# A change to a kernel

A Trainium2 kernel in Tile for eight cores. Each change is traced through the code before it is run; then its result is given, and at the end why.

## The inputs

From the reference program:

~~~python
kernel_name = 'mk_seq_postln_d1_jaxref_r4_ce4fcf'
_drawn_inputs = setup_float32
def setup_float32(seed: int=0):
    np.random.seed(seed)
    _w = jnp.asarray
    def _L0_attn_setup():
        import jax, jax.numpy as jnp
        import numpy as np
        B, N, D = (2, 512, 256)
        H, FD, HD = (16, 16, 64)
        ENC = 128
        EPS = 1e-12
        RD = 4.0
        RRD = 2.0
        R2 = float(np.sqrt(2.0))
        def taylor_exp(x):
            x2 = (x[..., :, None] * x[..., None, :]).reshape(*x.shape[:-1], FD * FD) / R2
            return jnp.concatenate([jnp.ones_like(x[..., :1]), x / RRD, x2 / RD], axis=-1)
        key = jax.random.key(0)
        ks = jax.random.split(key, 7)
        s = 1.0 / np.sqrt(D)
        x = jax.random.normal(ks[0], (B, N, D), dtype=jnp.float32)
        Wq = jax.random.normal(ks[1], (H * FD, D), dtype=jnp.float32) * s
        Wk = jax.random.normal(ks[2], (H * FD, D), dtype=jnp.float32) * s
        Wv = jax.random.normal(ks[3], (H * HD, D), dtype=jnp.float32) * s
        Wk_enc = jax.random.normal(ks[4], (H * FD, D), dtype=jnp.float32) * s
        Wv_enc = jax.random.normal(ks[5], (H * HD, D), dtype=jnp.float32) * s
        Wout = jax.random.normal(ks[6], (D, H * HD), dtype=jnp.float32) * s
        return {'x': x, 'Wq': Wq, 'Wk': Wk, 'Wv': Wv, 'Wk_enc': Wk_enc, 'Wv_enc': Wv_enc, 'Wout': Wout}
    _L0_attn_in = _L0_attn_setup()
    def _L0_ffn_setup():
        import jax, jax.numpy as jnp
        import numpy as np
        E, H, I = (8, 256, 1024)
        B, S = (4, 512)
        key = jax.random.key(0)
        k0, k1, k2, k3 = jax.random.split(key, 4)
        s = 0.02
        return {'hidden_states': jax.random.normal(k0, (B, S, H), dtype=jnp.float32), 'w1': jax.random.normal(k1, (E, H, I), dtype=jnp.float32) * s, 'b1': jnp.zeros((E, I), dtype=jnp.float32), 'w2': jax.random.normal(k2, (E, I, H), dtype=jnp.float32) * s, 'b2': jnp.zeros((E, H), dtype=jnp.float32), 'wr': jax.random.normal(k3, (H, E), dtype=jnp.float32) * s, 'br': jnp.zeros((E,), dtype=jnp.float32)}
    _L0_ffn_in = _L0_ffn_setup()
    _d = {'L0_attn_x': _L0_attn_in['x'], 'L0_attn_Wq': _L0_attn_in['Wq'], 'L0_attn_Wk': _L0_attn_in['Wk'], 'L0_attn_Wv': _L0_attn_in['Wv'], 'L0_attn_Wk_enc': _L0_attn_in['Wk_enc'], 'L0_attn_Wv_enc': _L0_attn_in['Wv_enc'], 'L0_attn_Wout': _L0_attn_in['Wout'], 'L0_ffn_w1': _L0_ffn_in['w1'], 'L0_ffn_b1': _L0_ffn_in['b1'], 'L0_ffn_w2': _L0_ffn_in['w2'], 'L0_ffn_b2': _L0_ffn_in['b2'], 'L0_ffn_wr': _L0_ffn_in['wr'], 'L0_ffn_br': _L0_ffn_in['br']}
    _x0 = _d['L0_attn_x']
    _d['L0_attn_x'] = jax.random.normal(jax.random.fold_in(jax.random.key(0), 1), (8, 512, 256), dtype=_x0.dtype)
    del _x0
    return _d
def setup_float32(seed=0):
    import zlib
    import numpy as np
    out = dict(_drawn_inputs(seed))
    spreads = {'L0_ffn_b1': (0.0, 0.409), 'L0_ffn_b2': (0.0, 0.1), 'L0_ffn_br': (0.0, 0.1)}
    factors = {}
    for name, (base, spread) in spreads.items():
        noise = np.random.default_rng([zlib.crc32(name.encode()), seed]).standard_normal(out[name].shape)
        drawn = base * np.exp(spread * noise) if base else spread * noise
        out[name] = jnp.asarray(drawn.astype(out[name].dtype))
    for name, factor in factors.items():
        out[name] = (out[name] * factor).astype(out[name].dtype)
    return out
def setup_inputs():
    return {k: jnp.asarray(v).astype(jnp.bfloat16) for k, v in setup_float32(0).items()}
~~~

## The kernel

This version passes the check below.

~~~python
from collections import deque
import concourse.bass as bass
from concourse import mybir
from concourse.masks import make_identity
from concourse.replica_groups import PhysicalAddress, get_dma_mask_from_physical, logical_to_physical_core_id
DT = mybir.dt
AF = mybir.ActivationFunctionType
ALU = mybir.AluOpType
BF = DT.bfloat16
F32 = DT.float32
AX = mybir.AxisListType
P = 128
NT = 4
D = 256
H = 16
HD = 64
E = 8
I = 1024
def input_shard_spec():
    return {"L0_attn_x": (("core_a", "core_b", "hbm"), None, None)}
def kernel(tc, ins, outs):
    nc = tc.nc
    out = outs[0]
    from contextlib import ExitStack
    with ExitStack() as st:
        cp = st.enter_context(tc.tile_pool(name="const", bufs=1))
        wk = st.enter_context(tc.tile_pool(name="work", bufs=2))
        ps = st.enter_context(tc.tile_pool(name="psum", bufs=2, space=bass.MemoryType.PSUM))
        body(tc, nc, ins, out, cp, wk, ps)
def body(tc, nc, ins, out, cp, wk, ps):
    V, S, G, T = nc.vector, nc.scalar, nc.gpsimd, nc.tensor
    x_d = ins["L0_attn_x"]
    g = lambda n: ins["L0_" + n][:]
    def ct(shape, dt, name):
        return cp.tile(shape, dt, name=name)
    uid = [0]
    def psS(dt=F32, shape=None):
        uid[0] += 1
        return ps.tile(shape or [P, 1024], dt, name=f"S{uid[0]}", tag="S", bufs=2)
    def psY(dt=F32, shape=None):
        uid[0] += 1
        return ps.tile(shape or [P, 512], dt, name=f"Y{uid[0]}", tag="Y", bufs=3)
    def psM(dt=F32, shape=None):
        uid[0] += 1
        return ps.tile(shape or [P, 512], dt, name=f"M{uid[0]}", tag="M", bufs=1)
    warm = ct([P, 512], BF, "warm")
    wsc = ct([P, 8], F32, "wsc")
    def keep_warm(n, w=512):
        p_ = psY()
        for _ in range(n):
            T.matmul(p_[:, 0:w], lhsT=warm[:, 0:P], rhs=warm[:, 0:w], start=True, stop=True, skip_group_check=True)
    hm = ct([P, 8], F32, "hm")
    V.memset(hm[:], 1.0)
    G.affine_select(hm[:], hm[:], pattern=[[-16, 8]], compare_op=ALU.is_ge, fill=0.0, base=0, channel_multiplier=1)
    G.affine_select(hm[:], hm[:], pattern=[[16, 8]], compare_op=ALU.is_ge, fill=0.0, base=15, channel_multiplier=-1)
    ident = ct([P, P], BF, "ident")
    make_identity(nc, ident[:])
    ones = ct([P, 512], BF, "ones")
    V.memset(ones[:], 1.0)
    tri = ct([P, P], BF, "tri")
    G.affine_select(tri[:], ones[:, 0:P], pattern=[[1, P]], compare_op=ALU.is_ge, fill=0.0, base=0, channel_multiplier=-1)
    tris = ct([P, P], BF, "tris")
    G.affine_select(tris[:], ones[:, 0:P], pattern=[[1, P]], compare_op=ALU.is_ge, fill=0.0, base=-1, channel_multiplier=-1)
    mhalf = ct([P, 1], F32, "mhalf")
    V.memset(mhalf[:], -0.5)
    iota_h = ct([P, 512], DT.float16, "iota_h")
    G.iota(iota_h[:], pattern=[[1, 512]], base=1, channel_multiplier=0, allow_small_or_imprecise_dtypes=True)
    iota8 = ct([P, E], F32, "iota8")
    V.tensor_scalar(iota8[:], iota_h[:, 0:E], -1.0, None, ALU.add)
    cyc = [0]
    def evac(dst, src):
        cyc[0] += 1
        if cyc[0] % 2:
            V.tensor_copy(dst, src)
        else:
            S.copy(dst, src)
    V.memset(warm[:], 0.0)
    S.activation(wsc[:], warm[:, 0:8], AF.Gelu)
    xT = ct([P, 2, 512], BF, "xT")
    wqT = ct([P, 2, D], BF, "wqT")
    wkT = ct([P, 2, D], BF, "wkT")
    wkeT = ct([P, 2, D], BF, "wkeT")
    wvT = ct([P, 2, 1024], BF, "wvT")
    wveT = ct([P, 2, 1024], BF, "wveT")
    WO = ct([P, 8, 272], BF, "WO")
    for d_, s_ in ((xT, x_d[0]), (wqT, g("attn_Wq")), (wkT, g("attn_Wk")), (wkeT, g("attn_Wk_enc")),
                   (wveT, g("attn_Wv_enc")), (wvT, g("attn_Wv")), (WO[:, :, 0:256], g("attn_Wout"))):
        nc.sync.dma_start_transpose(out=d_[:, :, :], in_=s_)
    wo = ct([P, 2, 1024], BF, "wo")
    nc.sync.dma_start(out=wo[:], in_=g("attn_Wout").rearrange("(t p) d -> p t d", p=P))
    w1 = [ct([P, 2, I], BF, f"w1_{e}") for e in range(E)]
    w2 = [ct([P, 8, D], BF, f"w2_{e}") for e in range(E)]
    for e in range(E):
        nc.sync.dma_start(out=w1[e][:], in_=g("ffn_w1")[e].rearrange("(k p) i -> p k i", p=P))
        nc.sync.dma_start(out=w2[e][:], in_=g("ffn_w2")[e].rearrange("(k p) d -> p k d", p=P))
    wr = ct([P, 2, E], BF, "wr")
    nc.scalar.dma_start(out=wr[:], in_=g("ffn_wr").rearrange("(t p) e -> p t e", p=P))
    br_p = ct([P, E], BF, "br_p")
    G.memset(br_p[:], 0.0)
    nc.scalar.dma_start(out=br_p[0:1, :], in_=g("ffn_br").rearrange("(o e) -> o e", o=1))
    b1_p = ct([P, I], BF, "b1_p")
    G.memset(b1_p[:], 0.0)
    nc.scalar.dma_start(out=b1_p[0:E, :], in_=g("ffn_b1"))
    b2_r = ct([P, E, D], BF, "b2_r")
    G.memset(b2_r[:], 0.0)
    nc.scalar.dma_start(out=b2_r[0:1, :, :], in_=g("ffn_b2").rearrange("(o e) d -> o e d", o=1))
    keep_warm(7)
    qf = ct([P, 2, 512], BF, "qf")
    kT = ct([P, 2, 512], BF, "kT")
    keT = ct([P, 2, P], BF, "keT")
    qm = [wk.tile([P, 8, 512], BF, name=f"qm{t}", tag="big") for t in range(2)]
    for t in range(2):
        for w_, d_, n_ in ((wqT, qf, 512), (wkeT, keT, P), (wkT, kT, 512)):
            p_ = psY()
            for dk in range(2):
                T.matmul(p_[:, 0:n_], lhsT=w_[:, dk, t * P:(t + 1) * P], rhs=xT[:, dk, 0:n_], start=dk == 0, stop=dk == 1)
            evac(d_[:, t, :], p_[:, 0:n_])
        for h in range(8):
            V.tensor_scalar(qm[t][:, h, :], qf[:, t, :], hm[:, h:h + 1], None, ALU.mult)
    vt = [ct([P, H, 65], BF, f"v{m}") for m in range(5)]
    vc = [vt[0]] + [ct([P, H, 65], BF, f"vc{m}") for m in range(1, 4)]
    for m in range(5):
        G.memset(vt[m][:, :, 64:65], 1.0)
        p_ = psS()
        w_ = wveT if m == 0 else wvT
        tt = 0 if m == 0 else m - 1
        for hf in range(2):
            for dk in range(2):
                T.matmul(p_[:, hf * 512:(hf + 1) * 512], lhsT=xT[:, dk, tt * P:(tt + 1) * P],
                         rhs=w_[:, dk, hf * 512:(hf + 1) * 512], start=dk == 0, stop=dk == 1)
        evac(vt[m][:, :, 0:64], p_[:].rearrange("p (h e) -> p h e", e=64))
        if 1 <= m <= 3:
            G.tensor_tensor(vc[m][:], vc[m - 1][:], vt[m][:], ALU.add)
    every = ct([P, 8, NT, D], BF, "every")
    G.memset(every[:], 0.0)
    IW = ct([P, 2, 264], BF, "IW")
    lc = ct([P, 2, E], F32, "lc")
    def wout_prep():
        p_ = psM()
        for k in range(8):
            for dk in range(2):
                T.matmul(p_[:, k * E:(k + 1) * E], lhsT=wo[:, dk, k * P:(k + 1) * P], rhs=wr[:, dk, :], start=dk == 0, stop=dk == 1)
        for dk in range(2):
            T.matmul(p_[:, 64:72], lhsT=ones[:, 0:P], rhs=wr[:, dk, :], start=dk == 0, stop=dk == 1)
        T.matmul(p_[:, 72:80], lhsT=ones[:, 0:P], rhs=br_p[:], start=True, stop=True)
        V.tensor_copy(WO[:, :, 256:264], p_[:, 0:64].rearrange("p (k e) -> p k e", e=E))
        V.tensor_copy(lc[:], p_[:, 64:80].rearrange("p (k e) -> p k e", e=E))
        G.memset(IW[:], 0.0)
        for dk in range(2):
            G.tensor_copy(IW[:, dk, dk * P:(dk + 1) * P], ident[:])
            G.tensor_copy(IW[:, dk, 256:264], wr[:, dk, :])
    b1T = ct([P, 8, E], F32, "b1T")
    def b1_prep():
        p_ = psM()
        for m in range(8):
            T.matmul(p_[:, m * E:(m + 1) * E], lhsT=b1_p[:, m * P:(m + 1) * P], rhs=ident[:, 0:E], start=True, stop=True)
        V.tensor_copy(b1T[:], p_[:, 0:64].rearrange("p (k e) -> p k e", e=E))
    ADD1 = (0, 1)
    yn = [wk.tile([P, 1024], BF, name=f"yn{j}", tag="yn", bufs=2) for j in range(NT)]
    x1 = ct([P, NT, D], F32, "x1")
    x1b = ct([P, NT, D], BF, "x1b")
    oh = ct([P, NT, 2, E], BF, "oh")
    gate = ct([P, NT], F32, "gate")
    dl = ct([P, NT], F32, "dl")
    ORDER = (1, 2, 3, 0)
    fill = deque()
    Atiles = {}
    def do_fill(budget):
        while fill and budget > 0:
            c_, f_ = fill.popleft()
            f_()
            budget -= c_
    def score_unit(j, t, m):
        s_ = psS()
        k_ = keT[:, t, :] if m == 0 else kT[:, t, (m - 1) * P:m * P]
        for q_ in range(2):
            T.matmul(s_[:, q_ * 512:(q_ + 1) * 512], lhsT=k_, rhs=qm[t][:, 4 * q_:4 * q_ + 4, j * P:(j + 1) * P],
                     start=True, stop=True)
        uid[0] += 1
        a_ = wk.tile([P, 8, P], BF, name=f"A{uid[0]}", tag="A", bufs=12)
        S.activation(a_[:], s_[:].rearrange("p (h n) -> p h n", n=P), AF.Square, bias=1.0, scale=0.25)
        if j in ADD1:
            V.tensor_scalar(a_[:], a_[:], 1.0, None, ALU.add)
        if m == j + 1:
            G.affine_select(a_[:], a_[:], pattern=[[0, 8], [1, P]], compare_op=ALU.is_ge, fill=0.0, base=0, channel_multiplier=-1)
        Atiles[(j, t, m)] = a_
    def av_group(j, t, half):
        y_ = psY()
        yv = y_[:, 0:260].rearrange("p (h e) -> p h e", e=65)
        h0 = t * 8 + half * 4
        def consts():
            T.matmul(y_[:, 0:260], lhsT=ones[:, 0:P], rhs=vc[j][:, h0:h0 + 4, :], start=True, stop=False, skip_group_check=True)
            T.matmul(y_[:, 0:260], lhsT=tri[:], rhs=vt[j + 1][:, h0:h0 + 4, :], start=False, stop=False, skip_group_check=True)
        if j not in ADD1:
            fill.append((230, consts))
        def head(i_):
            def f():
                for m in range(j + 2):
                    T.matmul(yv[:, i_, :], lhsT=Atiles[(j, t, m)][:, half * 4 + i_, :], rhs=vt[m][:, h0 + i_, :],
                             start=j in ADD1 and m == 0, stop=m == j + 1, skip_group_check=True)
            return f
        for i_ in range(4):
            fill.append((30 * (j + 2), head(i_)))
        def norm():
            z_ = wk.tile([P, 4], F32, name=f"z{j}_{t}_{half}", tag="z", bufs=4)
            V.tensor_scalar(z_[:], yv[:, :, 64], 2e-12, None, ALU.add)
            V.reciprocal(z_[:], z_[:])
            V.tensor_tensor(yn[j][:, h0 * 64:(h0 + 4) * 64].rearrange("p (h e) -> p h e", e=64), yv[:, :, 0:64],
                            z_[:].unsqueeze(2).broadcast_to([P, 4, 64]), ALU.mult)
        fill.append((0, norm))
    def post(j):
        yT = wk.tile([P, 8, P], BF, name=f"yT{j}", tag="yT", bufs=2)
        def tr():
            t_ = psM(BF, [P, 1024])
            for k in range(8):
                T.transpose(t_[:, k * P:(k + 1) * P], yn[j][:, k * P:(k + 1) * P], ident[:])
            V.tensor_copy(yT[:], t_[:].rearrange("p (a b) -> p a b", b=P))
        fill.append((450, tr))
        def proj():
            r_ = psM()
            for dk in range(2):
                T.matmul(r_[:, 0:264], lhsT=xT[:, dk, j * P:(j + 1) * P], rhs=IW[:, dk, :], start=dk == 0, stop=False)
            for k in range(8):
                T.matmul(r_[:, 0:264], lhsT=yT[:, k, :], rhs=WO[:, k, 0:264], start=False, stop=k == 7)
            st_ = wk.tile([P, 6], F32, name=f"st{j}", tag="st", bufs=2)
            mv = wk.tile([P, 2], F32, name=f"mv{j}", tag="mv", bufs=2)
            rs = wk.tile([P, 1], F32, name=f"rs{j}", tag="rs", bufs=2)
            V.bn_stats(st_[:], r_[:, 0:256])
            V.bn_aggr(mv[:], st_[:])
            V.tensor_scalar(rs[:], mv[:, 1:2], 1e-5, None, ALU.add)
            G.tensor_tensor(rs[:], rs[:], mhalf[:], ALU.pow)
            lg = wk.tile([P, E], F32, name=f"lg{j}", tag="lg", bufs=2)
            l2 = wk.tile([P, E], F32, name=f"l2{j}", tag="l2", bufs=2)
            V.tensor_scalar(l2[:], lc[:, 0, :], mv[:, 0:1], None, ALU.mult)
            V.tensor_tensor(lg[:], r_[:, 256:264], l2[:], ALU.subtract)
            V.scalar_tensor_tensor(lg[:], lg[:], rs[:, 0:1], lc[:, 1, :], ALU.mult, ALU.add)
            mx = wk.tile([P, 8], F32, name=f"mx{j}", tag="mx", bufs=2)
            mi = wk.tile([P, 8], DT.uint32, name=f"mi{j}", tag="mi", bufs=2)
            ef = wk.tile([P, 1], F32, name=f"ef{j}", tag="ef", bufs=2)
            V.max(mx[:], lg[:])
            V.max_index(mi[:], mx[:], lg[:])
            V.tensor_copy(ef[:], mi[:, 0:1])
            V.tensor_scalar(oh[:, j, 0, :], iota8[:], ef[:, 0:1], None, ALU.is_equal)
            V.tensor_scalar(oh[:, j, 1, :], iota8[:], ef[:, 0:1], None, ALU.is_gt)
            V.tensor_scalar(x1b[:, j, :], r_[:, 0:256], mv[:, 0:1], rs[:, 0:1], ALU.subtract, ALU.mult)
            V.tensor_scalar(x1[:, j, :], r_[:, 0:256], mv[:, 0:1], rs[:, 0:1], ALU.subtract, ALU.mult)
            V.tensor_tensor(dl[:, j:j + 1], mx[:, 0:1], mx[:, 1:2], ALU.subtract)
        fill.append((1100, proj))
    for j in ORDER:
        for t in range(2):
            for m in range(j + 2):
                score_unit(j, t, m)
                do_fill(500)
            for half in range(2):
                av_group(j, t, half)
        post(j)
        if j == 1:
            wout_prep()
            b1_prep()
    do_fill(1e9)
    keep_warm(8)
    rk = psY()
    cn = psM()
    z32 = warm[:, 0:32]
    T.matmul(rk[:, 0:32], lhsT=ones[:, 0:P], rhs=z32, start=True, stop=False, skip_group_check=True)
    for jj in range(NT):
        j = ORDER[jj]
        T.matmul(cn[:, 0:16], lhsT=ones[:, 0:P], rhs=oh[:, j, :, :], start=jj == 0, stop=jj == NT - 1)
        T.matmul(rk[:, j * E:(j + 1) * E], lhsT=tris[:], rhs=oh[:, j, 0, :], start=False, stop=False, skip_group_check=True)
        for k in range(jj + 1, NT):
            T.matmul(rk[:, ORDER[k] * E:(ORDER[k] + 1) * E], lhsT=ones[:, 0:P], rhs=oh[:, j, 0, :], start=False,
                     stop=jj == NT - 1, skip_group_check=True)
    meta = ct([1, 16], DT.int32, "meta")
    cnf = ct([P, 8], F32, "cnf")
    val = ct([P, NT, E], F32, "val")
    V.tensor_scalar(meta[:, 0:8], cn[0:1, 0:8], 1.0, None, ALU.max)
    V.scalar_tensor_tensor(val[:], rk[:, 0:32].rearrange("p (j e) -> p j e", e=E), 1.0, oh[:, :, 0, :], ALU.add, ALU.mult)
    V.tensor_copy(meta[:, 8:16], cn[0:1, 8:16])
    V.tensor_copy(cnf[:], cn[:, 8:16])
    def setup(eng, specs):
        r = [eng.alloc_register(f"cnt{i_}_{str(eng.engine)[-4:]}") for i_ in range(E)]
        eng.load(r, meta[0:1, 0:E])
        c = [eng.snap(x_, min_val=1, max_val=512) for x_ in r]
        regs = [eng.alloc_register(f"cst{i_}_{str(eng.engine)[-4:]}") for i_ in range(3)]
        for r_, v_ in zip(regs, (1, 512, 2)):
            eng.reg_mov(r_, v_)
        one, w_, two = (eng.snap(r_, min_val=v_, max_val=v_) for r_, v_ in zip(regs, (1, 512, 2)))
        out_ = []
        for si, second in enumerate(specs):
            d2 = (w_, two) if second else (one, one)
            sh = [eng.shape_register(si * E + e) for e in range(E)]
            for h_ in range(2):
                eng.move_shape(sh[4 * h_:4 * h_ + 4], [[(one, c[4 * h_ + e]), d2, (one, one), (one, one)] for e in range(4)])
            out_.append(sh)
        return out_
    (sh_pe,) = setup(T, [False])
    sh_v1, sh_v2 = setup(V, [False, True])
    (sh_a,) = setup(S, [False])
    ro = [V.alloc_register(f"off{i_}") for i_ in range(E)]
    V.load(ro, meta[0:1, E:2 * E])
    o_dve = [V.snap(x_, min_val=0, max_val=512) for x_ in ro]
    def at(shape, name):
        return wk.tile(shape, BF, name=name, tag="A", bufs=12)
    keep_warm(4)
    xes, hts = {}, {}
    pt2 = [at([P, 2, 512], f"PT{s}") for s in range(2)]
    PT = [pt2[s // 2][:, s % 2] for s in range(NT)]
    ysT = ct([P, 2, 1024], BF, "ysT")
    yes = [at([P, 2, 512], f"ye{i_}") for i_ in range(2)]
    pm2 = [at([P, 2, 512], f"Pm{j}") for j in range(2)]
    Pm = [pm2[j // 2][:, j % 2] for j in range(NT)]
    for y_ in yes:
        G.memset(y_[:], 0.0)
    sl8 = ct([P, NT, E], F32, "sl8")
    slot = ct([P, NT], F32, "slot")
    gt = ct([P, NT], F32, "gt")
    def disp(e):
        pe_ = wk.tile([P, NT, 512], BF, name=f"pe{e}", tag="pe", bufs=2)
        s_ = psS(F32, [P, 2, 512])
        for j in range(NT):
            V.tensor_scalar(pe_[:, j, :].shape_from_register(sh_v1[e]), iota_h[:].shape_from_register(sh_v1[e]),
                            val[:, j, e:e + 1], None, ALU.is_equal)
        for k in range(2):
            for j in range(NT):
                T.matmul(s_[:, k, :].shape_from_register(sh_pe[e]), lhsT=x1b[:, j, k * P:(k + 1) * P],
                         rhs=pe_[:, j, :].shape_from_register(sh_pe[e]), start=j == 0, stop=j == NT - 1)
        xe = wk.tile([P, 2, 512], BF, name=f"xe{e}", tag="xe", bufs=2)
        V.tensor_copy(xe[:].shape_from_register(sh_v2[e]), s_[:].shape_from_register(sh_v2[e]))
        xes[e] = xe
    def up(e):
        ht = wk.tile([P, 8, 512], BF, name=f"ht{e}", tag="big", bufs=2)
        hts[e] = ht
        for mp in range(4):
            s_ = psS(F32, [P, 2, 512])
            for mm in range(2):
                m = mp * 2 + mm
                o_ = s_[:, mm, :]
                for k in range(2):
                    T.matmul(o_.shape_from_register(sh_pe[e]), lhsT=w1[e][:, k, m * P:(m + 1) * P],
                             rhs=xes[e][:, k, :].shape_from_register(sh_pe[e]), start=k == 0, stop=k == 1)
                S.activation(ht[:, m, :].shape_from_register(sh_a[e]), o_.shape_from_register(sh_a[e]), AF.Gelu,
                             bias=b1T[:, m, e:e + 1])
    def down(e):
        ye = yes[e % 2]
        for m2 in range(2):
            p_ = psY()
            o_ = p_[:].shape_from_register(sh_pe[e])
            T.matmul(o_, lhsT=b2_r[:, e, m2 * P:(m2 + 1) * P], rhs=ones[:].shape_from_register(sh_pe[e]), start=True, stop=False)
            for k in range(8):
                T.matmul(o_, lhsT=w2[e][:, k, m2 * P:(m2 + 1) * P], rhs=hts[e][:, k, :].shape_from_register(sh_pe[e]),
                         start=False, stop=k == 7)
            V.tensor_copy(ye[:, m2, :].shape_from_register(sh_v1[e]), p_[:].shape_from_register(sh_v1[e]))
        V.tensor_copy(ysT[:, :, bass.ds(o_dve[e], 512)], ye[:])
    def slots():
        V.tensor_tensor(sl8[:], oh[:, :, 0, :], cnf[:].unsqueeze(1).broadcast_to([P, NT, E]), ALU.mult)
        V.tensor_tensor(sl8[:], sl8[:], val[:], ALU.add)
        V.tensor_reduce(slot[:], sl8[:], AX.X, ALU.add)
        for j in range(NT):
            V.tensor_scalar(Pm[j], iota_h[:], slot[:, j:j + 1], None, ALU.is_equal)
        S.activation(gt[:], dl[:], AF.Tanh, scale=0.5)
        V.tensor_scalar(gate[:], gt[:], 0.5, 0.5, ALU.mult, ALU.add)
    def pt_build(s):
        t_ = psM(BF, [P, 1024])
        for j in range(NT):
            T.transpose(t_[:, j * P:(j + 1) * P], Pm[j][:, s * P:(s + 1) * P], ident[:])
        V.tensor_copy(PT[s], t_[:, 0:512])
    disp(0)
    for e in range(E):
        up(e)
        if e + 1 < E:
            disp(e + 1)
        if e == 1:
            slots()
        if 2 <= e < 2 + NT:
            pt_build(e - 2)
        if e:
            down(e - 1)
    down(E - 1)
    ys = at([P, NT, D], "ys")
    for s in range(NT):
        t_ = psY(BF, [P, 1024])
        for dk in range(2):
            T.transpose(t_[:, dk * P:(dk + 1) * P], ysT[:, dk, s * P:(s + 1) * P], ident[:])
        V.tensor_copy(ys[:, s, :], t_[:, 0:256])
    mine = at([P, NT, D], "mine")
    for j in range(NT):
        p_ = psY()
        for s in range(NT):
            T.matmul(p_[:, 0:256], lhsT=PT[s][:, j * P:(j + 1) * P], rhs=ys[:, s, :], start=s == 0, stop=s == NT - 1)
        x2 = wk.tile([P, D], F32, name=f"x2{j}", tag="x2", bufs=2)
        V.scalar_tensor_tensor(x2[:], p_[:, 0:256], gate[:, j:j + 1], x1[:, j, :], ALU.mult, ALU.add)
        st_ = wk.tile([P, 6], F32, name=f"st2{j}", tag="st", bufs=2)
        mv = wk.tile([P, 2], F32, name=f"mv2{j}", tag="mv", bufs=2)
        rs = wk.tile([P, 1], F32, name=f"rs2{j}", tag="rs", bufs=2)
        V.bn_stats(st_[:], x2[:])
        V.bn_aggr(mv[:], st_[:])
        V.tensor_scalar(rs[:], mv[:, 1:2], 1e-5, None, ALU.add)
        G.tensor_tensor(rs[:], rs[:], mhalf[:], ALU.pow)
        V.tensor_scalar(mine[:, j, :], x2[:], mv[:, 0:1], rs[:, 0:1], ALU.subtract, ALU.mult)
    gather(tc, nc, out, mine, every)
def gather(tc, nc, out, mine, every):
    def engines(src, dst):
        mask = get_dma_mask_from_physical(src, dst)
        return mask, bin(mask).count("1")
    with tc.collective(replica_groups=[list(range(8))], shared_outs=[every[:]], sems=NT) as cc:
        for arm in tc.SwitchCoreId([mybir.EngineType.Pool]):
            rank = arm.logical % 8
            base = arm.logical - rank
            phys = [logical_to_physical_core_id(base + r, arm.node_id_4) for r in range(8)]
            root = PhysicalAddress.from_phys(phys[0], node_id=arm.node_id_4)
            if not rank:
                cc.wait_entry_barrier(synchronizes=[])
            for j in range(NT):
                if rank:
                    cc.remote_dma(every[:, rank, j, :], mine[:, j, :], remote_sem=cc.sems[j], pid=root.pnc,
                                  routing_id=root.rid, dma_engine_mask=engines(phys[rank], phys[0])[0])
                else:
                    cc.wait_inc(cc.sems[j], sum(engines(phys[r], phys[0])[1] for r in range(1, 8)),
                                acquire=[every[:, 1:8, j, :]])
    for j in range(NT):
        nc.scalar.dma_start(out=out[0, j * P:(j + 1) * P, :], in_=mine[:, j, :])
        nc.sync.dma_start(out=out[1:8, j * P:(j + 1) * P, :].rearrange("r p d -> p r d"), in_=every[:, 1:8, j, :])
~~~

## The check

Each version is built for the chip and then run in the instruction-level simulator with its race detector on. The run must end, and the outputs must be finite and agree with the reference within bounds. A version can fail by a data race, a semaphore race, a deadlock, NaN or inf, wrong values, a read of memory that it has not written, or a refusal by the build. The simulator fills memory that was never written with NaN and refuses most reads of bytes that still belong to an earlier tile. Tile gives a tile its slot at its first write; tiles of one tag take their slots in the order in which the code first writes them, while other ready work may be reordered; a deadlock over slots is found when the kernel is built. The race detector takes semaphore waits and drains, with what follows from them, as order. Queue order serves between TensorE's matmuls and transposes, except in the row-tile case below; on another engine it does not order a compute instruction's write after an earlier compute instruction's read, whatever the distance. It also counts as data races, when nothing orders them, two engines on one PSUM bank and 32-partition quadrant, reads included; two matmuls from different row tiles of one tiling mode into one bank and quadrant; and two Pool instructions in which different Q7 cores both read or both write the same 16 partitions, the cores being counted from each operand's start partition. A wait on an engine's compute instruction covers its earlier compute instructions. Most reads of SBUF or PSUM bytes last written under another tensor's name are refused, padding included.

## Change 1, to the kernel above

~~~diff
--- before.py
+++ after.py
@@ -25,9 +25,14 @@
     with ExitStack() as st:
         cp = st.enter_context(tc.tile_pool(name="const", bufs=1))
         wk = st.enter_context(tc.tile_pool(name="work", bufs=2))
-        ps = st.enter_context(tc.tile_pool(name="psum", bufs=2, space=bass.MemoryType.PSUM))
-        body(tc, nc, ins, out, cp, wk, ps)
-def body(tc, nc, ins, out, cp, wk, ps):
+        body(tc, nc, ins, out, cp, wk)
+def body(tc, nc, ins, out, cp, wk):
+    with tc.manual_schedule(engines={mybir.EngineType.PE, mybir.EngineType.Activation, mybir.EngineType.DVE}):
+        with tc.tile_pool(name="psum", bufs=1, space=bass.MemoryType.PSUM) as ps:
+            ctx = attention(tc, nc, ins, cp, wk, ps)
+        with tc.tile_pool(name="psum2", bufs=1, space=bass.MemoryType.PSUM) as ps:
+            ffn(tc, nc, out, cp, wk, ps, **ctx)
+def attention(tc, nc, ins, cp, wk, ps):
     V, S, G, T = nc.vector, nc.scalar, nc.gpsimd, nc.tensor
     x_d = ins["L0_attn_x"]
     g = lambda n: ins["L0_" + n][:]
@@ -49,6 +54,7 @@
         p_ = psY()
         for _ in range(n):
             T.matmul(p_[:, 0:w], lhsT=warm[:, 0:P], rhs=warm[:, 0:w], start=True, stop=True, skip_group_check=True)
+    V.memset(warm[:], 0.0)
     hm = ct([P, 8], F32, "hm")
     V.memset(hm[:], 1.0)
     G.affine_select(hm[:], hm[:], pattern=[[-16, 8]], compare_op=ALU.is_ge, fill=0.0, base=0, channel_multiplier=1)
@@ -57,8 +63,6 @@
     make_identity(nc, ident[:])
     ones = ct([P, 512], BF, "ones")
     V.memset(ones[:], 1.0)
-    tri = ct([P, P], BF, "tri")
-    G.affine_select(tri[:], ones[:, 0:P], pattern=[[1, P]], compare_op=ALU.is_ge, fill=0.0, base=0, channel_multiplier=-1)
     tris = ct([P, P], BF, "tris")
     G.affine_select(tris[:], ones[:, 0:P], pattern=[[1, P]], compare_op=ALU.is_ge, fill=0.0, base=-1, channel_multiplier=-1)
     mhalf = ct([P, 1], F32, "mhalf")
@@ -66,15 +70,6 @@
     iota_h = ct([P, 512], DT.float16, "iota_h")
     G.iota(iota_h[:], pattern=[[1, 512]], base=1, channel_multiplier=0, allow_small_or_imprecise_dtypes=True)
     iota8 = ct([P, E], F32, "iota8")
-    V.tensor_scalar(iota8[:], iota_h[:, 0:E], -1.0, None, ALU.add)
-    cyc = [0]
-    def evac(dst, src):
-        cyc[0] += 1
-        if cyc[0] % 2:
-            V.tensor_copy(dst, src)
-        else:
-            S.copy(dst, src)
-    V.memset(warm[:], 0.0)
     S.activation(wsc[:], warm[:, 0:8], AF.Gelu)
     xT = ct([P, 2, 512], BF, "xT")
     wqT = ct([P, 2, D], BF, "wqT")
@@ -109,28 +104,35 @@
     kT = ct([P, 2, 512], BF, "kT")
     keT = ct([P, 2, P], BF, "keT")
     qm = [wk.tile([P, 8, 512], BF, name=f"qm{t}", tag="big") for t in range(2)]
-    for t in range(2):
-        for w_, d_, n_ in ((wqT, qf, 512), (wkeT, keT, P), (wkT, kT, 512)):
-            p_ = psY()
-            for dk in range(2):
-                T.matmul(p_[:, 0:n_], lhsT=w_[:, dk, t * P:(t + 1) * P], rhs=xT[:, dk, 0:n_], start=dk == 0, stop=dk == 1)
-            evac(d_[:, t, :], p_[:, 0:n_])
+    def proj_qk(w_, t, n_):
+        p_ = psY()
+        for dk in range(2):
+            T.matmul(p_[:, 0:n_], lhsT=w_[:, dk, t * P:(t + 1) * P], rhs=xT[:, dk, 0:n_], start=dk == 0, stop=dk == 1)
+        return p_[:, 0:n_]
+    def mask_q(t):
         for h in range(8):
             V.tensor_scalar(qm[t][:, h, :], qf[:, t, :], hm[:, h:h + 1], None, ALU.mult)
+    qp = [proj_qk(wqT, t, 512) for t in range(2)]
+    V.tensor_copy(qf[:, 0, :], qp[0])
+    S.copy(qf[:, 1, :], qp[1])
+    mask_q(0)
+    for t in range(2):
+        S.copy(kT[:, t, :], proj_qk(wkT, t, 512))
+    for t in range(2):
+        S.copy(keT[:, t, :], proj_qk(wkeT, t, P))
+    V.tensor_scalar(iota8[:], iota_h[:, 0:E], -1.0, None, ALU.add)
     vt = [ct([P, H, 65], BF, f"v{m}") for m in range(5)]
-    vc = [vt[0]] + [ct([P, H, 65], BF, f"vc{m}") for m in range(1, 4)]
     for m in range(5):
         G.memset(vt[m][:, :, 64:65], 1.0)
-        p_ = psS()
-        w_ = wveT if m == 0 else wvT
-        tt = 0 if m == 0 else m - 1
-        for hf in range(2):
+    def v_half(m, hf):
+        def f():
+            p_ = psY()
+            w_, tt = (wveT, 0) if m == 0 else (wvT, m - 1)
             for dk in range(2):
-                T.matmul(p_[:, hf * 512:(hf + 1) * 512], lhsT=xT[:, dk, tt * P:(tt + 1) * P],
-                         rhs=w_[:, dk, hf * 512:(hf + 1) * 512], start=dk == 0, stop=dk == 1)
-        evac(vt[m][:, :, 0:64], p_[:].rearrange("p (h e) -> p h e", e=64))
-        if 1 <= m <= 3:
-            G.tensor_tensor(vc[m][:], vc[m - 1][:], vt[m][:], ALU.add)
+                T.matmul(p_[:], lhsT=xT[:, dk, tt * P:(tt + 1) * P], rhs=w_[:, dk, hf * 512:(hf + 1) * 512],
+                         start=dk == 0, stop=dk == 1)
+            S.copy(vt[m][:, 8 * hf:8 * hf + 8, 0:64], p_[:].rearrange("p (h e) -> p h e", e=64))
+        return f
     every = ct([P, 8, NT, D], BF, "every")
     G.memset(every[:], 0.0)
     IW = ct([P, 2, 264], BF, "IW")
@@ -145,17 +147,16 @@
         T.matmul(p_[:, 72:80], lhsT=ones[:, 0:P], rhs=br_p[:], start=True, stop=True)
         V.tensor_copy(WO[:, :, 256:264], p_[:, 0:64].rearrange("p (k e) -> p k e", e=E))
         V.tensor_copy(lc[:], p_[:, 64:80].rearrange("p (k e) -> p k e", e=E))
-        G.memset(IW[:], 0.0)
-        for dk in range(2):
-            G.tensor_copy(IW[:, dk, dk * P:(dk + 1) * P], ident[:])
-            G.tensor_copy(IW[:, dk, 256:264], wr[:, dk, :])
+    G.memset(IW[:], 0.0)
+    for dk in range(2):
+        G.tensor_copy(IW[:, dk, dk * P:(dk + 1) * P], ident[:])
+        G.tensor_copy(IW[:, dk, 256:264], wr[:, dk, :])
     b1T = ct([P, 8, E], F32, "b1T")
     def b1_prep():
         p_ = psM()
         for m in range(8):
             T.matmul(p_[:, m * E:(m + 1) * E], lhsT=b1_p[:, m * P:(m + 1) * P], rhs=ident[:, 0:E], start=True, stop=True)
         V.tensor_copy(b1T[:], p_[:, 0:64].rearrange("p (k e) -> p k e", e=E))
-    ADD1 = (0, 1)
     yn = [wk.tile([P, 1024], BF, name=f"yn{j}", tag="yn", bufs=2) for j in range(NT)]
     x1 = ct([P, NT, D], F32, "x1")
     x1b = ct([P, NT, D], BF, "x1b")
@@ -164,11 +165,13 @@
     dl = ct([P, NT], F32, "dl")
     ORDER = (1, 2, 3, 0)
     fill = deque()
-    Atiles = {}
+    Atiles, R, N = {}, {}, {}
+    NA = 14
     def do_fill(budget):
         while fill and budget > 0:
             c_, f_ = fill.popleft()
-            f_()
+            if f_ is not None:
+                f_()
             budget -= c_
     def score_unit(j, t, m):
         s_ = psS()
@@ -177,10 +180,9 @@
             T.matmul(s_[:, q_ * 512:(q_ + 1) * 512], lhsT=k_, rhs=qm[t][:, 4 * q_:4 * q_ + 4, j * P:(j + 1) * P],
                      start=True, stop=True)
         uid[0] += 1
-        a_ = wk.tile([P, 8, P], BF, name=f"A{uid[0]}", tag="A", bufs=12)
+        a_ = wk.tile([P, 8, P], BF, name=f"A{uid[0]}", tag="A", bufs=NA)
         S.activation(a_[:], s_[:].rearrange("p (h n) -> p h n", n=P), AF.Square, bias=1.0, scale=0.25)
-        if j in ADD1:
-            V.tensor_scalar(a_[:], a_[:], 1.0, None, ALU.add)
+        V.tensor_scalar(a_[:], a_[:], 1.0, None, ALU.add)
         if m == j + 1:
             G.affine_select(a_[:], a_[:], pattern=[[0, 8], [1, P]], compare_op=ALU.is_ge, fill=0.0, base=0, channel_multiplier=-1)
         Atiles[(j, t, m)] = a_
@@ -188,16 +190,11 @@
         y_ = psY()
         yv = y_[:, 0:260].rearrange("p (h e) -> p h e", e=65)
         h0 = t * 8 + half * 4
-        def consts():
-            T.matmul(y_[:, 0:260], lhsT=ones[:, 0:P], rhs=vc[j][:, h0:h0 + 4, :], start=True, stop=False, skip_group_check=True)
-            T.matmul(y_[:, 0:260], lhsT=tri[:], rhs=vt[j + 1][:, h0:h0 + 4, :], start=False, stop=False, skip_group_check=True)
-        if j not in ADD1:
-            fill.append((230, consts))
         def head(i_):
             def f():
                 for m in range(j + 2):
                     T.matmul(yv[:, i_, :], lhsT=Atiles[(j, t, m)][:, half * 4 + i_, :], rhs=vt[m][:, h0 + i_, :],
-                             start=j in ADD1 and m == 0, stop=m == j + 1, skip_group_check=True)
+                             start=m == 0, stop=m == j + 1, skip_group_check=True)
             return f
         for i_ in range(4):
             fill.append((30 * (j + 2), head(i_)))
@@ -214,7 +211,7 @@
             t_ = psM(BF, [P, 1024])
             for k in range(8):
                 T.transpose(t_[:, k * P:(k + 1) * P], yn[j][:, k * P:(k + 1) * P], ident[:])
-            V.tensor_copy(yT[:], t_[:].rearrange("p (a b) -> p a b", b=P))
+            S.copy(yT[:], t_[:].rearrange("p (a b) -> p a b", b=P))
         fill.append((450, tr))
         def proj():
             r_ = psM()
@@ -233,76 +230,114 @@
             l2 = wk.tile([P, E], F32, name=f"l2{j}", tag="l2", bufs=2)
             V.tensor_scalar(l2[:], lc[:, 0, :], mv[:, 0:1], None, ALU.mult)
             V.tensor_tensor(lg[:], r_[:, 256:264], l2[:], ALU.subtract)
-            V.scalar_tensor_tensor(lg[:], lg[:], rs[:, 0:1], lc[:, 1, :], ALU.mult, ALU.add)
+            R[j] = (r_, mv, rs, lg)
+        fill.append((1350, proj))
+        def route():
+            r_, mv, rs, lg = R[j]
+            nm = N[j] = wk.tile([P, 1], F32, name=f"nm{j}", tag="nm", bufs=2)
             mx = wk.tile([P, 8], F32, name=f"mx{j}", tag="mx", bufs=2)
             mi = wk.tile([P, 8], DT.uint32, name=f"mi{j}", tag="mi", bufs=2)
             ef = wk.tile([P, 1], F32, name=f"ef{j}", tag="ef", bufs=2)
+            V.scalar_tensor_tensor(lg[:], lg[:], rs[:, 0:1], lc[:, 1, :], ALU.mult, ALU.add)
+            V.scalar_tensor_tensor(nm[:], mv[:, 0:1], -1.0, rs[:], ALU.mult, ALU.mult)
             V.max(mx[:], lg[:])
             V.max_index(mi[:], mx[:], lg[:])
             V.tensor_copy(ef[:], mi[:, 0:1])
             V.tensor_scalar(oh[:, j, 0, :], iota8[:], ef[:, 0:1], None, ALU.is_equal)
             V.tensor_scalar(oh[:, j, 1, :], iota8[:], ef[:, 0:1], None, ALU.is_gt)
-            V.tensor_scalar(x1b[:, j, :], r_[:, 0:256], mv[:, 0:1], rs[:, 0:1], ALU.subtract, ALU.mult)
+            S.activation(x1b[:, j, :], r_[:, 0:256], AF.Identity, scale=rs[:, 0:1], bias=nm[:, 0:1])
+            V.tensor_tensor(dl[:, j:j + 1], mx[:, 0:1], mx[:, 1:2], ALU.subtract)
+        def late():
+            r_, mv, rs, lg = R[j]
             V.tensor_scalar(x1[:, j, :], r_[:, 0:256], mv[:, 0:1], rs[:, 0:1], ALU.subtract, ALU.mult)
-            V.tensor_tensor(dl[:, j:j + 1], mx[:, 0:1], mx[:, 1:2], ALU.subtract)
-        fill.append((1100, proj))
+        def late_act():
+            r_, mv, rs, lg = R[j]
+            S.activation(x1[:, j, :], r_[:, 0:256], AF.Identity, scale=rs[:, 0:1], bias=N[j][:, 0:1])
+        if j != ORDER[-1]:
+            fill.append((600, None))
+        fill.append((0, route))
+        fill.append((0, late if j != ORDER[-1] else late_act))
+    for m, hf in ((0, 0), (1, 0), (2, 0), (0, 1), (1, 1), (2, 1)):
+        fill.append((530, v_half(m, hf)))
+    first = True
     for j in ORDER:
         for t in range(2):
-            for m in range(j + 2):
+            for m in [*range(1, j + 2), 0]:
                 score_unit(j, t, m)
-                do_fill(500)
+                if first:
+                    first = False
+                    mask_q(1)
+                do_fill(800)
             for half in range(2):
                 av_group(j, t, half)
+            if j == ORDER[0] and t == 0:
+                fill.append((300, wout_prep))
+                fill.append((300, b1_prep))
+            if j == ORDER[0]:
+                for hf in range(2):
+                    fill.append((530, v_half(3 + t, hf)))
         post(j)
-        if j == 1:
-            wout_prep()
-            b1_prep()
     do_fill(1e9)
     keep_warm(8)
     rk = psY()
-    cn = psM()
-    z32 = warm[:, 0:32]
-    T.matmul(rk[:, 0:32], lhsT=ones[:, 0:P], rhs=z32, start=True, stop=False, skip_group_check=True)
+    cn = psY()
+    T.matmul(rk[:, 0:32], lhsT=ones[:, 0:P], rhs=warm[:, 0:32], start=True, stop=False, skip_group_check=True)
     for jj in range(NT):
         j = ORDER[jj]
-        T.matmul(cn[:, 0:16], lhsT=ones[:, 0:P], rhs=oh[:, j, :, :], start=jj == 0, stop=jj == NT - 1)
-        T.matmul(rk[:, j * E:(j + 1) * E], lhsT=tris[:], rhs=oh[:, j, 0, :], start=False, stop=False, skip_group_check=True)
         for k in range(jj + 1, NT):
             T.matmul(rk[:, ORDER[k] * E:(ORDER[k] + 1) * E], lhsT=ones[:, 0:P], rhs=oh[:, j, 0, :], start=False,
-                     stop=jj == NT - 1, skip_group_check=True)
+                     stop=False, skip_group_check=True)
+        T.matmul(cn[:, 0:16], lhsT=ones[:, 0:P], rhs=oh[:, j, :, :], start=jj == 0, stop=jj == NT - 1)
+        T.matmul(rk[:, j * E:(j + 1) * E], lhsT=tris[:], rhs=oh[:, j, 0, :], start=False, stop=jj == NT - 1,
+                 skip_group_check=True)
     meta = ct([1, 16], DT.int32, "meta")
     cnf = ct([P, 8], F32, "cnf")
     val = ct([P, NT, E], F32, "val")
     V.tensor_scalar(meta[:, 0:8], cn[0:1, 0:8], 1.0, None, ALU.max)
+    V.tensor_copy(meta[:, 8:16], cn[0:1, 8:16])
     V.scalar_tensor_tensor(val[:], rk[:, 0:32].rearrange("p (j e) -> p j e", e=E), 1.0, oh[:, :, 0, :], ALU.add, ALU.mult)
-    V.tensor_copy(meta[:, 8:16], cn[0:1, 8:16])
     V.tensor_copy(cnf[:], cn[:, 8:16])
-    def setup(eng, specs):
-        r = [eng.alloc_register(f"cnt{i_}_{str(eng.engine)[-4:]}") for i_ in range(E)]
+    return dict(x1=x1, x1b=x1b, oh=oh, gate=gate, dl=dl, val=val, cnf=cnf, meta=meta, iota_h=iota_h,
+                ident=ident, ones=ones, warm=warm, w1=w1, w2=w2, b1T=b1T, b2_r=b2_r, mhalf=mhalf, every=every, NA=NA)
+def ffn(tc, nc, out, cp, wk, ps, x1, x1b, oh, gate, dl, val, cnf, meta, iota_h, ident, ones, warm, w1, w2, b1T,
+        b2_r, mhalf, every, NA):
+    V, S, G, T = nc.vector, nc.scalar, nc.gpsimd, nc.tensor
+    uid = [0]
+    def ct(shape, dt, name):
+        return cp.tile(shape, dt, name=name)
+    def psU(dt=F32, shape=None):
+        uid[0] += 1
+        return ps.tile(shape or [P, 512], dt, name=f"U{uid[0]}", tag="U", bufs=4)
+    def psX():
+        uid[0] += 1
+        return ps.tile([P, 2, 512], F32, name=f"X{uid[0]}", tag="X", bufs=1)
+    def psD(dt=F32, shape=None):
+        uid[0] += 1
+        return ps.tile(shape or [P, 512], dt, name=f"D{uid[0]}", tag="D", bufs=2)
+    def counts(eng):
+        key = str(eng.engine)[-4:].replace(".", "_")
+        cs = [eng.alloc_register(f"cs{i_}_{key}") for i_ in range(3)]
+        for r_, v_ in zip(cs, (1, 512, 2)):
+            eng.reg_mov(r_, v_)
+        r = [eng.alloc_register(f"cnt{i_}_{key}") for i_ in range(E)]
         eng.load(r, meta[0:1, 0:E])
-        c = [eng.snap(x_, min_val=1, max_val=512) for x_ in r]
-        regs = [eng.alloc_register(f"cst{i_}_{str(eng.engine)[-4:]}") for i_ in range(3)]
-        for r_, v_ in zip(regs, (1, 512, 2)):
-            eng.reg_mov(r_, v_)
-        one, w_, two = (eng.snap(r_, min_val=v_, max_val=v_) for r_, v_ in zip(regs, (1, 512, 2)))
-        out_ = []
-        for si, second in enumerate(specs):
-            d2 = (w_, two) if second else (one, one)
-            sh = [eng.shape_register(si * E + e) for e in range(E)]
-            for h_ in range(2):
-                eng.move_shape(sh[4 * h_:4 * h_ + 4], [[(one, c[4 * h_ + e]), d2, (one, one), (one, one)] for e in range(4)])
-            out_.append(sh)
-        return out_
-    (sh_pe,) = setup(T, [False])
-    sh_v1, sh_v2 = setup(V, [False, True])
-    (sh_a,) = setup(S, [False])
-    ro = [V.alloc_register(f"off{i_}") for i_ in range(E)]
-    V.load(ro, meta[0:1, E:2 * E])
-    o_dve = [V.snap(x_, min_val=0, max_val=512) for x_ in ro]
+        return cs, r
+    def shapes(eng, cs, r, base, pair):
+        one, w_, two = cs
+        d2 = (w_, two) if pair else (one, one)
+        sh = [eng.shape_register(base + e) for e in range(E)]
+        for h_ in range(2):
+            eng.move_shape(sh[4 * h_:4 * h_ + 4], [[(one, r[4 * h_ + e]), d2, (one, one), (one, one)] for e in range(4)])
+        return sh
+    cs_v, r_v = counts(V)
+    sh_v1 = shapes(V, cs_v, r_v, 0, False)
+    cs_p, r_p = counts(T)
+    sh_pe = shapes(T, cs_p, r_p, 0, False)
+    cs_a, r_a = counts(S)
+    sh_a = shapes(S, cs_a, r_a, 0, False)
     def at(shape, name):
-        return wk.tile(shape, BF, name=name, tag="A", bufs=12)
-    keep_warm(4)
-    xes, hts = {}, {}
+        return wk.tile(shape, BF, name=name, tag="A", bufs=NA)
+    xes, hts, pes = {}, {}, {}
     pt2 = [at([P, 2, 512], f"PT{s}") for s in range(2)]
     PT = [pt2[s // 2][:, s % 2] for s in range(NT)]
     ysT = ct([P, 2, 1024], BF, "ysT")
@@ -314,36 +349,36 @@
     sl8 = ct([P, NT, E], F32, "sl8")
     slot = ct([P, NT], F32, "slot")
     gt = ct([P, NT], F32, "gt")
-    def disp(e):
+    def pbuild(e):
         pe_ = wk.tile([P, NT, 512], BF, name=f"pe{e}", tag="pe", bufs=2)
-        s_ = psS(F32, [P, 2, 512])
         for j in range(NT):
             V.tensor_scalar(pe_[:, j, :].shape_from_register(sh_v1[e]), iota_h[:].shape_from_register(sh_v1[e]),
                             val[:, j, e:e + 1], None, ALU.is_equal)
+        pes[e] = pe_
+    def disp(e):
+        s_ = psX()
         for k in range(2):
             for j in range(NT):
                 T.matmul(s_[:, k, :].shape_from_register(sh_pe[e]), lhsT=x1b[:, j, k * P:(k + 1) * P],
-                         rhs=pe_[:, j, :].shape_from_register(sh_pe[e]), start=j == 0, stop=j == NT - 1)
+                         rhs=pes[e][:, j, :].shape_from_register(sh_pe[e]), start=j == 0, stop=j == NT - 1)
         xe = wk.tile([P, 2, 512], BF, name=f"xe{e}", tag="xe", bufs=2)
         V.tensor_copy(xe[:].shape_from_register(sh_v2[e]), s_[:].shape_from_register(sh_v2[e]))
         xes[e] = xe
-    def up(e):
-        ht = wk.tile([P, 8, 512], BF, name=f"ht{e}", tag="big", bufs=2)
-        hts[e] = ht
-        for mp in range(4):
-            s_ = psS(F32, [P, 2, 512])
-            for mm in range(2):
-                m = mp * 2 + mm
-                o_ = s_[:, mm, :]
-                for k in range(2):
-                    T.matmul(o_.shape_from_register(sh_pe[e]), lhsT=w1[e][:, k, m * P:(m + 1) * P],
-                             rhs=xes[e][:, k, :].shape_from_register(sh_pe[e]), start=k == 0, stop=k == 1)
-                S.activation(ht[:, m, :].shape_from_register(sh_a[e]), o_.shape_from_register(sh_a[e]), AF.Gelu,
-                             bias=b1T[:, m, e:e + 1])
+    def up(e, ms):
+        if e not in hts:
+            hts[e] = wk.tile([P, 8, 512], BF, name=f"ht{e}", tag="big", bufs=2)
+        for m in ms:
+            s_ = psU()
+            o_ = s_[:]
+            for k in range(2):
+                T.matmul(o_.shape_from_register(sh_pe[e]), lhsT=w1[e][:, k, m * P:(m + 1) * P],
+                         rhs=xes[e][:, k, :].shape_from_register(sh_pe[e]), start=k == 0, stop=k == 1)
+            S.activation(hts[e][:, m, :].shape_from_register(sh_a[e]), o_.shape_from_register(sh_a[e]), AF.Gelu,
+                         bias=b1T[:, m, e:e + 1])
     def down(e):
         ye = yes[e % 2]
         for m2 in range(2):
-            p_ = psY()
+            p_ = psD()
             o_ = p_[:].shape_from_register(sh_pe[e])
             T.matmul(o_, lhsT=b2_r[:, e, m2 * P:(m2 + 1) * P], rhs=ones[:].shape_from_register(sh_pe[e]), start=True, stop=False)
             for k in range(8):
@@ -360,16 +395,25 @@
         S.activation(gt[:], dl[:], AF.Tanh, scale=0.5)
         V.tensor_scalar(gate[:], gt[:], 0.5, 0.5, ALU.mult, ALU.add)
     def pt_build(s):
-        t_ = psM(BF, [P, 1024])
+        t_ = psD(BF, [P, 1024])
         for j in range(NT):
             T.transpose(t_[:, j * P:(j + 1) * P], Pm[j][:, s * P:(s + 1) * P], ident[:])
         V.tensor_copy(PT[s], t_[:, 0:512])
+    pbuild(0)
+    sh_v2 = shapes(V, cs_v, r_v, E, True)
     disp(0)
+    pbuild(1)
+    ro = [V.alloc_register(f"off{i_}") for i_ in range(E)]
+    V.load(ro, meta[0:1, E:2 * E])
+    o_dve = [V.snap(x_, min_val=0, max_val=512) for x_ in ro]
     for e in range(E):
-        up(e)
+        up(e, range(0, 4))
         if e + 1 < E:
             disp(e + 1)
-        if e == 1:
+        up(e, range(4, 8))
+        if e + 2 < E:
+            pbuild(e + 2)
+        if e == 0:
             slots()
         if 2 <= e < 2 + NT:
             pt_build(e - 2)
@@ -377,26 +421,37 @@
             down(e - 1)
     down(E - 1)
     ys = at([P, NT, D], "ys")
-    for s in range(NT):
-        t_ = psY(BF, [P, 1024])
-        for dk in range(2):
-            T.transpose(t_[:, dk * P:(dk + 1) * P], ysT[:, dk, s * P:(s + 1) * P], ident[:])
-        V.tensor_copy(ys[:, s, :], t_[:, 0:256])
-    mine = at([P, NT, D], "mine")
+    for h_ in range(2):
+        t_ = psD(BF, [P, 1024])
+        for s in range(2):
+            for dk in range(2):
+                T.transpose(t_[:, s * 256 + dk * P:s * 256 + (dk + 1) * P], ysT[:, dk, (2 * h_ + s) * P:(2 * h_ + s + 1) * P], ident[:])
+        (V.tensor_copy if h_ == 0 else S.copy)(ys[:, 2 * h_:2 * h_ + 2, :], t_[:, 0:512].rearrange("p (s d) -> p s d", d=D))
+    mine = [at([P, D], f"mine{j}") for j in range(NT)]
+    pst = []
     for j in range(NT):
-        p_ = psY()
+        p_ = psU()
         for s in range(NT):
             T.matmul(p_[:, 0:256], lhsT=PT[s][:, j * P:(j + 1) * P], rhs=ys[:, s, :], start=s == 0, stop=s == NT - 1)
-        x2 = wk.tile([P, D], F32, name=f"x2{j}", tag="x2", bufs=2)
-        V.scalar_tensor_tensor(x2[:], p_[:, 0:256], gate[:, j:j + 1], x1[:, j, :], ALU.mult, ALU.add)
+        pst.append(p_)
+    x2s, mvs, rss = {}, {}, {}
+    def ln_a(j):
+        x2 = x2s[j] = wk.tile([P, D], F32, name=f"x2{j}", tag="x2", bufs=2)
         st_ = wk.tile([P, 6], F32, name=f"st2{j}", tag="st", bufs=2)
-        mv = wk.tile([P, 2], F32, name=f"mv2{j}", tag="mv", bufs=2)
-        rs = wk.tile([P, 1], F32, name=f"rs2{j}", tag="rs", bufs=2)
+        mv = mvs[j] = wk.tile([P, 2], F32, name=f"mv2{j}", tag="mv", bufs=2)
+        rs = rss[j] = wk.tile([P, 1], F32, name=f"rs2{j}", tag="rs", bufs=2)
+        V.scalar_tensor_tensor(x2[:], pst[j][:, 0:256], gate[:, j:j + 1], x1[:, j, :], ALU.mult, ALU.add)
         V.bn_stats(st_[:], x2[:])
         V.bn_aggr(mv[:], st_[:])
         V.tensor_scalar(rs[:], mv[:, 1:2], 1e-5, None, ALU.add)
         G.tensor_tensor(rs[:], rs[:], mhalf[:], ALU.pow)
-        V.tensor_scalar(mine[:, j, :], x2[:], mv[:, 0:1], rs[:, 0:1], ALU.subtract, ALU.mult)
+    def ln_b(j):
+        V.tensor_scalar(mine[j][:], x2s[j][:], mvs[j][:, 0:1], rss[j][:, 0:1], ALU.subtract, ALU.mult)
+    ln_a(0)
+    for j in range(1, NT):
+        ln_a(j)
+        ln_b(j - 1)
+    ln_b(NT - 1)
     gather(tc, nc, out, mine, every)
 def gather(tc, nc, out, mine, every):
     def engines(src, dst):
@@ -412,11 +467,11 @@
                 cc.wait_entry_barrier(synchronizes=[])
             for j in range(NT):
                 if rank:
-                    cc.remote_dma(every[:, rank, j, :], mine[:, j, :], remote_sem=cc.sems[j], pid=root.pnc,
+                    cc.remote_dma(every[:, rank, j, :], mine[j][:], remote_sem=cc.sems[j], pid=root.pnc,
                                   routing_id=root.rid, dma_engine_mask=engines(phys[rank], phys[0])[0])
                 else:
                     cc.wait_inc(cc.sems[j], sum(engines(phys[r], phys[0])[1] for r in range(1, 8)),
                                 acquire=[every[:, 1:8, j, :]])
     for j in range(NT):
-        nc.scalar.dma_start(out=out[0, j * P:(j + 1) * P, :], in_=mine[:, j, :])
+        nc.scalar.dma_start(out=out[0, j * P:(j + 1) * P, :], in_=mine[j][:])
         nc.sync.dma_start(out=out[1:8, j * P:(j + 1) * P, :].rearrange("r p d -> p r d"), in_=every[:, 1:8, j, :])
~~~

### Trace

**Step 1. The hunks in order.**
- The PSUM pool splits into "psum" (attention) and "psum2" (ffn), under `tc.manual_schedule` for PE, Activation and DVE.
- The `warm` memset moves up. `tri`, `vc`, `evac` and the `consts` matmuls go, and the `iota8` write moves down.
- Projections become `proj_qk`, with evacuation split between DVE and ACT. `mask_q(1)` comes after the first score unit.
- V projections become six plus four `v_half` entries in `fill`, in tag Y.
- `IW` is built outside `wout_prep`, and the preps become fill entries.
- Every j now adds 1 to the A tile. Tag A has 14 slots.
- `proj` splits into `proj`, `route` and `late`/`late_act`. `x1b` is written by ACT. New tag "nm".
- `cn` moves from M to Y, and the rank matmuls are reordered.
- Registers and shapes are rebuilt without `snap` on counts. `sh_v2` is set later.
- ffn uses tags U (4), X (1) and D (2). `pbuild` is separate, and `up` is cut in halves.
- The tail packs two transposed pairs per bank, `mine` becomes four tiles, and the layer norm is staggered.

**Step 2. PSUM space.** Attention: S is 2 × 4 KiB = 4 banks, Y 3, M 1, so 8. Ffn: U 4, X one tile of 2 banks, D 2, so 8. The pools follow one another, so both fit in 16 KiB. In SBUF, tag A grows by 4 KiB while three `vc` tiles of 2080 bytes and `tri` leave. The total shrinks.

**Step 3. Can an in-order queue wait on a slot released by later code?** The A tiles have to be counted.
- j=1, t=0: three units, each followed by `do_fill(800)`. Two 530 entries fit (800, 270, -260), so all six halves are out. A1 to A3 are live.
- Unit 4 pops eight heads at 90 each, both norms and `wout_prep`. Unit 5 pops `b1_prep` and `v_half(3,0)`. Unit 6 pops `v_half(3,1)`.
- j=2: unit 7 pops the eight heads and `v_half(4,0)`. Unit 8 pops `v_half(4,1)` and `tr(1)`, unit 9 `proj(1)`, and unit 10 the empty entry, `route` and `late`.
- j=3, t=0 makes units 15 to 19, whose heads finish in unit 21. At most seven A tiles are live against `NA = 14`.

No A slot waits on code that follows it.

**Step 4. Are `vt` halves written before their heads?** j=1 reads `vt[0..2]`: t=0 uses heads 0–7 (hf 0), t=1 the others, and all six halves are issued by unit 3. j=2 first reads `vt[3]` in unit 11, written in units 5 and 6. j=3 reads `vt[4]` in unit 20, written in units 7 and 8. Column 64 comes from the five memsets. Every byte has a writer.

**Step 5. Tags Y and M.** A `y_` tile is created early, but its slot comes at the first head matmul. Four heads and the norm follow in FIFO order, with no other Y tile left open inside. Two `qp` tiles plus the warm tile make three; both `qp` copies precede the first `kT` matmul. M runs wout, b1, `tr(1)`, `proj(1)`, `route`/`late`, then `tr(2)`. The last reader of `r_` always stands before the next `tr` in the queue. At the end warm, `rk` and `cn` occupy three Y slots.

**Step 6. Are `WO[:, :, 256:264]`, `lc` and `IW` ready for `proj(1)`?** `wout_prep` is issued in unit 4 and `proj(1)` in unit 9. `IW` is filled by Pool after the `wr` DMA in code. Tracked dependencies cover all three.

**Step 7. Values for j = 2 and 3.** `(1+s/4)^2 + 1` is twice `1 + s/4 + s²/32`, and the factor cancels in the normalisation. The diagonal block still gets `affine_select` with fill 0 after the add, so masked entries are 0. The removed constants had supplied that same 1. Rounding now matches what j=0 and 1 already had.

**Step 8. Accumulation bits.** `start=m == 0` clears the bits of the whole bank at each head. By the PSUM page of the Trainium skill this clears bits, not data, and each head finishes its m loop before the next starts, so earlier sums stay. `rk` is seeded by a start matmul over columns 0:32 and then only accumulates; the order of adds does not matter. `cn` lies in its own bank.

**Step 9. ACT and DVE on one bank.** `r_` is read by DVE (`bn_stats`, `lg`), then by ACT for `x1b`, then by DVE in `late`. All are accesses to one tracked tile, which Tile serialises by bank. `nm` is `(mean·-1)·rs`, so Identity with that scale and bias gives `(r-mean)·rs`. Its operands are [P,1] fp32 in SBUF, legal for ScalarE. `N[j]` is set in `route` before `late_act`.

**Step 10. Registers.** Can the shape registers hold stale counts? `move_shape` gets raw `cs` and `r` registers. Neither list is written again after `reg_mov` and `load`, and DVE keeps order, so the later `sh_v2` still sees them. It uses registers 8–15, while `pbuild(0)` uses 0–7. `sh_v2` is assigned before `disp(0)`. Whether `move_shape` demands snapped bounds is not shown.

**Step 11. FFN slots.**
- `pbuild(2)` in trip 0 needs pe0, read by `disp(0)` before.
- `disp(e+1)` needs the xe slot of e-1, done in `up(e-1)`.
- `hts[e]` needs `down(e-2)`, issued in trip e-1. In trip 7, `down(6)` precedes the final `down(7)`.
- X has one tile, copied by DVE before the next `disp`.
- `pt_build(s)` runs in trips 2 to 5; `Pm` is written in trip 0.
- Tag A holds yes 2, Pm 2, PT 2, ys 1 and mine 4, so 11 of 14.

Partial PSUM tiles are read through counts equal to those written.

**Step 12. Tail.** `t_` takes blocks at 0, 128, 256 and 384, all 512 copied. Four `pst` tiles fill the four U slots. `ln_a(2)` reuses x2/mv/rs slot 0 after `ln_b(0)`. The order is a0, a1, b0, a2, b1, a3, b2, b3, so two buffers suffice. The gather reads `mine[j]`, written in full; semaphore counts are untouched.

**Step 13. Weighing.** No dependency points forward in program order, no unwritten byte is read, and the arithmetic is equivalent. The riskiest new access is ACT's read of `r_` beside the DVE reads, closed by all of them being tracked accesses of one tile and by `late` preceding the next `psM` write. What remains is builder behaviour on raw registers and on a collective inside the manual schedule. The forecast is a pass.

Verdict before the run: it passes the check (chance of passing: 80 in 100).

### Result

The version passed the check.

## Why change 1 passed

A near version deadlocked:

~~~text
concourse.bass_interp.DeadlockException: Deadlock detected!
Core 0, ins I-1041, BassTilePoolBoundary (release boundary of pool psum) from kernel.py::31 deadlocked waiting for instruction I-1164, InstTensorScalarPtr from kernel.py::252 to complete in instruction I-1041
Core 0, ins I-1042, BassTilePoolBoundary (alloc boundary of pool psum2) from kernel.py::33 deadlocked waiting for instruction I-1041, BassTilePoolBoundary (release boundary of pool psum) from kernel.py::31 to complete in instruction I-1042
[cut]
~~~

From that version to this one:

~~~diff
--- before.py
+++ after.py
@@ -166,5 +166,5 @@
     ORDER = (1, 2, 3, 0)
     fill = deque()
-    Atiles, R, last = {}, {}, []
+    Atiles, R, N = {}, {}, {}
     NA = 14
     def do_fill(budget):
@@ -235,5 +235,5 @@
         def route():
             r_, mv, rs, lg = R[j]
-            nm = wk.tile([P, 1], F32, name=f"nm{j}", tag="nm", bufs=2)
+            nm = N[j] = wk.tile([P, 1], F32, name=f"nm{j}", tag="nm", bufs=2)
             mx = wk.tile([P, 8], F32, name=f"mx{j}", tag="mx", bufs=2)
             mi = wk.tile([P, 8], DT.uint32, name=f"mi{j}", tag="mi", bufs=2)
@@ -251,11 +251,11 @@
             r_, mv, rs, lg = R[j]
             V.tensor_scalar(x1[:, j, :], r_[:, 0:256], mv[:, 0:1], rs[:, 0:1], ALU.subtract, ALU.mult)
+        def late_act():
+            r_, mv, rs, lg = R[j]
+            S.activation(x1[:, j, :], r_[:, 0:256], AF.Identity, scale=rs[:, 0:1], bias=N[j][:, 0:1])
         if j != ORDER[-1]:
             fill.append((600, None))
         fill.append((0, route))
-        if j != ORDER[-1]:
-            fill.append((0, late))
-        else:
-            last.append(late)
+        fill.append((0, late if j != ORDER[-1] else late_act))
     for m, hf in ((0, 0), (1, 0), (2, 0), (0, 1), (1, 1), (2, 1)):
         fill.append((530, v_half(m, hf)))
@@ -298,7 +298,7 @@
     V.scalar_tensor_tensor(val[:], rk[:, 0:32].rearrange("p (j e) -> p j e", e=E), 1.0, oh[:, :, 0, :], ALU.add, ALU.mult)
     V.tensor_copy(cnf[:], cn[:, 8:16])
-    return dict(x1=x1, x1b=x1b, oh=oh, gate=gate, dl=dl, val=val, cnf=cnf, meta=meta, late=last[0], iota_h=iota_h,
+    return dict(x1=x1, x1b=x1b, oh=oh, gate=gate, dl=dl, val=val, cnf=cnf, meta=meta, iota_h=iota_h,
                 ident=ident, ones=ones, warm=warm, w1=w1, w2=w2, b1T=b1T, b2_r=b2_r, mhalf=mhalf, every=every, NA=NA)
-def ffn(tc, nc, out, cp, wk, ps, x1, x1b, oh, gate, dl, val, cnf, meta, late, iota_h, ident, ones, warm, w1, w2, b1T,
+def ffn(tc, nc, out, cp, wk, ps, x1, x1b, oh, gate, dl, val, cnf, meta, iota_h, ident, ones, warm, w1, w2, b1T,
         b2_r, mhalf, every, NA):
     V, S, G, T = nc.vector, nc.scalar, nc.gpsimd, nc.tensor
@@ -415,5 +415,4 @@
             pbuild(e + 2)
         if e == 0:
-            late()
             slots()
         if 2 <= e < 2 + NT:
~~~

The easiest place to break was the last reader of the attention PSUM pool. Block 0 is last in `ORDER`, and its `x1[:, j, :]` is computed from `r_`, a `psM` tile of pool `psum`. Here `fill.append((0, late if j != ORDER[-1] else late_act))` queues that read, and `do_fill(1e9)` issues it before `attention` returns and the pool's `with` closes.

The near version put `late` in `last` and called it in `ffn` at `e == 0`, after `disp(0)` and `disp(1)`. The message says the release boundary of `psum` (I-1041) waits for I-1164, an InstTensorScalarPtr, and that the alloc boundary of `psum2` (I-1042) waits for I-1041. I-1164 is `late`'s `V.tensor_scalar`: the message places it at line 252, which by the hunk header is that line in the near version. The cut part likely closes the cycle: under `tc.manual_schedule` DVE keeps code order, so `late` stands behind `V.tensor_copy(xe[:]...)`, which reads a `psum2` tile that cannot exist before I-1042.

The rule comes from the message together with the code: a pool's release waits for every access of its tiles, and by default the next pool on its bytes waits for the release. Moving the read to ACT is not what removes the cycle; its place before the boundary is. `late` in the same fill position is not run.

On a chip. No chip run of this version is shown, and a pass in the simulator leaves that open.

The trace in hindsight. The forecast was right. Step 5 came nearest, with queue order over M, but its "before the next `tr`" has no object for j=0: no `psM` write follows `proj(0)`. Step 13 repeats this with "`late` preceding the next `psM` write", whereas the last block uses `late_act` and what matters there is the pool's end. Step 2 checked only that the two pools fit, and no step asked for a `psum` reader after the boundary. Step 9's list of the reads of `r_` leaves out that for j=0 the last read is ACT's. The fill budgets, the seven live A tiles, the `vt` units, 11 of 14 slots and the 8 banks recount correctly. The pass settles for build and simulator the doubts in steps 10 and 13 about raw registers in `move_shape` and a collective inside the manual schedule.

To carry over. When a kernel is split into successive PSUM pools under a manual schedule, list every deferred closure that reads a tile of the first pool and check that it is issued before that pool closes, not behind same-engine work on the second.
